# Decoder layer: squared causal attention, context mixing, quantised convolutional feed-forward

A Trainium2 kernel in raw Bass, and a series of changes to it. Each change is traced through the code, then its result is given.

The kernel runs a decoder layer over B batches: squared causal attention, a context mix with a GELU gate, and a feed-forward block with ternary weights and 8-bit activations around a three-tap convolution. Each of the five engines has its own instruction stream, with the first and last iterations peeled off a loop. In one iteration the attention of batch b is interleaved with the feed-forward of b - 1 and the projections of b + 1. Buffers such as `hs`, `cv`, `gl` and `A` have two halves used in turn, and `M` and `FB` hold the PSUM banks. Counting semaphores with a fixed increment per batch order the work of the batches, and `Chain` makes the vector engine wait for its own earlier results.

## The inputs

The reference program's inputs, by name, type and shape:

~~~text
x: float32 [8, 512, 256]
ctx_1024: float32 [8, 512, 256]
L0_attn_Wq: float32 [256, 256]
L0_attn_Wk: float32 [256, 256]
L0_attn_Wv: float32 [256, 256]
L0_attn_Wo: float32 [256, 256]
L0_ffn_w1: float32 [1024, 256]
L0_ffn_conv_w: float32 [1024, 1, 3]
L0_ffn_conv_b: float32 [1024]
L0_ffn_w2: float32 [256, 1024]
~~~

## The kernel

This version passes the check below.

~~~python
import concourse.bass as bass
from concourse import mybir
from contextlib import ExitStack
def decoder_layer(nc, x, ctx_rows, ctx_cols, w_qk, w_v, w_o, w_up, conv_w, conv_b, w_down, out):
    fp32 = mybir.dt.float32
    bf16 = mybir.dt.bfloat16
    ALU = mybir.AluOpType
    ACT = mybir.ActivationFunctionType
    AX = mybir.AxisListType
    B, L, D = x.shape
    F = w_up.shape[1]
    P = 128
    T = L // P
    KD = D // P
    NF = F // P
    HEADS, HD = 16, 16
    GROUP = 4
    GROUPS = HEADS // GROUP
    HALF = HEADS // 2
    BANK = 512
    QSCALE = float(HD) ** -0.5
    LN_EPS = 1e-5
    DEN_EPS = 1e-5
    CLIP = 1e-5
    MAGIC = 12582912.0
    PIECES = GROUP + 1
    NP = GROUPS * PIECES
    TILE_AT = [0, 640, None, 512]
    TILE2_AT = GROUP * 1024
    Q_PART = [0, 0, 1, 1, 0, 2, 1, 2]
    K_PART = [0, 1, 0, 1, 2, 0, 2, 1]
    NG = len(Q_PART)
    with ExitStack() as stack:
        def sb(name, shape, dt=fp32):
            return stack.enter_context(nc.sbuf_tensor(name, shape, dt))
        def sem(name):
            return stack.enter_context(nc.semaphore(name))
        ident = sb("ident", [P, P])
        identb = sb("identb", [P, P], bf16)
        ones = sb("ones", [P, P])
        neg_half = sb("neg_half", [P, T])
        wqk = sb("wqk", [P, KD, 2 * D])
        wv = sb("wv", [P, KD, D])
        wo = sb("wo", [P, KD, D])
        w_up_q = sb("w_up_q", [P, KD, F], bf16)
        w_dn_q = sb("w_dn_q", [P, NF, D], bf16)
        cw = sb("cw", [P, NF, 3])
        cb = sb("cb", [P, NF])
        wsum = sb("wsum", [P, 2])
        wmean = sb("wmean", [P, 2])
        wscale = sb("wscale", [P, 2])
        x_in = sb("x_in", [P, T, D])
        tok = sb("tok", [P, T, D])
        norm1T = sb("norm1T", [P, KD, L])
        parts = [sb(f"part_{n}", [P, 4, L], bf16) for n in ("high", "mid", "low")]
        rest = sb("rest", [P, 2, L])
        Qs = sb("Qs", [P, HALF, 2, L], bf16)
        Ks = sb("Ks", [P, HALF, 2, L], bf16)
        V1 = sb("V1", [P, T, HEADS, 32])
        st1, mv1, ve1, rs1 = sb("st1", [P, T, 6]), sb("mv1", [P, T, 2]), sb("ve1", [P, T]), sb("rs1", [P, T])
        x_res = sb("x_res", [P, T, D])
        A = sb("A", [P, 2, GROUP * 1280])
        oT = sb("oT", [P, GROUPS, L])
        gT = oT
        den = sb("den", [P, T, HEADS])
        rden = sb("rden", [P, T, HEADS])
        rowT = sb("rowT", [P, KD, L])
        x1 = sb("x1", [P, T, D])
        x2 = sb("x2", [P, T, D])
        ctxT = sb("ctxT", [P, KD, L])
        ctxR = sb("ctxR", [P, T, D])
        gl = sb("gl", [P, 2, L])
        st2, mv2, ve2, rs2 = sb("st2", [P, T, 6]), sb("mv2", [P, T, 2]), sb("ve2", [P, T]), sb("rs2", [P, T])
        xn3 = sb("xn3", [P, T, D])
        xq = sb("xq", [P, T, D], bf16)
        xqT = sb("xqT", [P, KD, L], bf16)
        sB = sb("sB", [P, L])
        hs = sb("hs", [P, 2, L + 2])
        cv = sb("cv", [P, 2, L])
        act_out = sb("act_out", [P, NF, L])
        w_raw = act_out[:, :, :].rearrange("p f t -> p (f t)")
        am = sb("am", [P, L])
        s2B = sB
        hq = sb("hq", [P, NF, L], bf16)
        st3, mv3, ve3, rs3 = sb("st3", [P, T, 6]), sb("mv3", [P, T, 2]), sb("ve3", [P, T]), sb("rs3", [P, T])
        mx3, sc3, sdq = sb("mx3", [P, T]), sb("sc3", [P, T]), sb("sdq", [P, T])
        mx4, sc4, sdq4 = sb("mx4", [P, T]), sb("sc4", [P, T]), sb("sdq4", [P, T])
        M = stack.enter_context(nc.psum_tensor("M", [P, 6, BANK], fp32))
        FB = stack.enter_context(nc.psum_tensor("FB", [P, 2, BANK], fp32))
        per = {}
        def psem(name, n):
            s = sem(name)
            per[name] = n
            return name, s
        w_qkv_loaded = sem("w_qkv_loaded")
        w_rest_loaded = sem("w_rest_loaded")
        waited = sem("waited")
        raw_loaded = sem("raw_loaded")
        consts_ready = sem("consts_ready")
        setup_dve = sem("setup_dve")
        wsum_ready = sem("wsum_ready")
        wtotal_ready = sem("wtotal_ready")
        weights_quantised = sem("weights_quantised")
        x_in_loaded = psem("x_in_loaded", 16)
        var1_ready = psem("var1_ready", 1)
        rstd1_ready = psem("rstd1_ready", 1)
        xn1_ready = psem("xn1_ready", 1)
        xn1T_in_psum = psem("xn1T_in_psum", KD)
        xn1T_ready = psem("xn1T_ready", KD)
        qk_in_psum = psem("qk_in_psum", 4)
        high_ready = psem("high_ready", 4)
        rest_ready = psem("rest_ready", 4)
        mid_ready = psem("mid_ready", 2)
        low_ready = psem("low_ready", 2)
        spread = psem("spread", 2 * NG * 16)
        v_in_psum = psem("v_in_psum", 2)
        v_ready = psem("v_ready", 2)
        pre_chain = psem("pre_chain", 2)
        x_res_ready = psem("x_res_ready", 16)
        ctx_loaded = psem("ctx_loaded", 32)
        scores_ready = psem("scores_ready", NP)
        squared = psem("squared", NP)
        masked = psem("masked", 3 * GROUPS)
        values_summed = psem("values_summed", GROUPS)
        oT_ready = psem("oT_ready", GROUPS)
        o_in_psum = psem("o_in_psum", T)
        o_normed = psem("o_normed", 1)
        onT_in_psum = psem("onT_in_psum", KD)
        onT_ready = psem("onT_ready", KD)
        wo_in_psum = psem("wo_in_psum", 2)
        x1_ready = psem("x1_ready", 2)
        var2_ready = psem("var2_ready", 1)
        rstd2_ready = psem("rstd2_ready", 1)
        xn2_ready = psem("xn2_ready", 1)
        xn2T_in_psum = psem("xn2T_in_psum", KD)
        xn2T_ready = psem("xn2T_ready", KD)
        h1_in_psum = psem("h1_in_psum", T)
        gelu_ready = psem("gelu_ready", T)
        gated = psem("gated", T)
        mix_in_psum = psem("mix_in_psum", 2)
        x2_ready = psem("x2_ready", 2)
        main_chain = psem("main_chain", 4)
        var3_ready = psem("var3_ready", 1)
        rstd3_ready = psem("rstd3_ready", 1)
        xq_ready = psem("xq_ready", 1)
        xqT_in_psum = psem("xqT_in_psum", 1)
        xqT_ready = psem("xqT_ready", 1)
        s_in_psum = psem("s_in_psum", 1)
        sB_ready = psem("sB_ready", 1)
        up_in_psum = psem("up_in_psum", NF)
        hs_ready = psem("hs_ready", NF)
        centre_ready = psem("centre_ready", NF)
        conv_ready = psem("conv_ready", NF)
        silu_ready = psem("silu_ready", NF)
        am_ready = psem("am_ready", 1)
        amT_in_psum = psem("amT_in_psum", 1)
        s2_ready = psem("s2_ready", 1)
        s2_in_psum = psem("s2_in_psum", 1)
        s2B_ready = psem("s2B_ready", 1)
        scaled = psem("scaled", NF)
        hq_ready = psem("hq_ready", NF // 2)
        down_in_psum = psem("down_in_psum", 2)
        out_ready = psem("out_ready", 1)
        out_stored = psem("out_stored", 16)
        ffn_chain = psem("ffn_chain", 10 + NF)
        hidden_chain = psem("hidden_chain", 5)
        def wait(eng, named, b, n):
            value = per[named[0]] * b + n
            if isinstance(value, int) and value <= 0:
                return
            eng.wait_ge(named[1], value)
        def settle(eng):
            eng.sem_inc(waited, 1)
        class Chain:
            def __init__(self, eng, named, b):
                self.eng, self.named, self.b, self.n = eng, named, b, 0
            def link(self, ins):
                self.n += 1
                ins.then_inc(self.named[1], 1)
                wait(self.eng, self.named, self.b, self.n)
            def end(self):
                assert self.n == per[self.named[0]], (self.named[0], self.n)
        def rows(dram, b):
            return dram[bass.ds(b, 1), :, :].rearrange("o (t p) d -> p (o t) d", p=P)
        block = stack.enter_context(nc.Block())
        @block.sync
        def _(sp):
            def load_x(b):
                wait(sp, xn1_ready, b, 0)
                settle(sp)
                wait(sp, x_res_ready, b, 0)
                settle(sp)
                sp.dma_start(x_in[:, :, :], rows(x, b)).then_inc(x_in_loaded[1], 16)
            def copy_x(b):
                wait(sp, x_in_loaded, b, 16)
                wait(sp, x1_ready, b, 0)
                sp.dma_start(x_res[:, :, :], x_in[:, :, :]).then_inc(x_res_ready[1], 16)
            def load_ctx(b):
                wait(sp, mix_in_psum, b, 0)
                settle(sp)
                sp.dma_start(ctxT[:, :, :], ctx_cols[bass.ds(b, 1), :, :].rearrange(
                    "o (k p) t -> p (o k) t", p=P)).then_inc(ctx_loaded[1], 16)
                sp.dma_start(ctxR[:, :, :], rows(ctx_rows, b)).then_inc(ctx_loaded[1], 16)
            def spread_side(b, side):
                dst, which = ((Qs, Q_PART), (Ks, K_PART))[side]
                wait(sp, scores_ready, b, 0)
                settle(sp)
                for part, ready, n in ((0, high_ready, 2), (1, mid_ready, 1), (2, low_ready, 1)):
                    wait(sp, ready, b, n * (side + 1))
                    for g in range(NG):
                        if which[g] == part:
                            sp.dma_start(dst[16 * g:16 * g + 16, :, :, :].rearrange("d h m t -> d (h m t)"),
                                         parts[part][:, 2 * side:2 * side + 2, :].rearrange("p m t -> p (m t)")
                                         ).then_inc(spread[1], 16)
            def store(b):
                wait(sp, out_ready, b, 1)
                settle(sp)
                sp.dma_start(rows(out, b), xn3[:, :, :]).then_inc(out_stored[1], 16)
            def iteration(b, ahead, behind):
                if ahead:
                    load_x(b + 1)
                load_ctx(b)
                if ahead:
                    spread_side(b + 1, 0)
                    copy_x(b + 1)
                    spread_side(b + 1, 1)
                if behind:
                    store(b - 1)
            load_x(0)
            sp.dma_start(wqk[:, :, :], w_qk.rearrange("(k p) n -> p k n", p=P)).then_inc(w_qkv_loaded, 16)
            sp.dma_start(wv[:, :, :], w_v.rearrange("(k p) n -> p k n", p=P)).then_inc(w_qkv_loaded, 16)
            copy_x(0)
            spread_side(0, 0)
            sp.dma_start(wo[:, :, :], w_o.rearrange("(k p) n -> p k n", p=P)).then_inc(w_rest_loaded, 16)
            spread_side(0, 1)
            sp.dma_start(cw[:, :, :], conv_w).then_inc(w_rest_loaded, 16)
            sp.dma_start(cb[:, :], conv_b).then_inc(w_rest_loaded, 16)
            sp.dma_start(w_raw[:, 0:KD * F].rearrange("p (k n) -> p k n", k=KD),
                         w_up.rearrange("(k p) n -> p k n", p=P)).then_inc(raw_loaded, 16)
            sp.dma_start(w_raw[:, KD * F:2 * KD * F].rearrange("p (f n) -> p f n", f=NF),
                         w_down.rearrange("(f p) n -> p f n", p=P)).then_inc(raw_loaded, 16)
            iteration(0, True, False)
            with sp.Fori(1, B - 1) as b:
                iteration(b, True, True)
            iteration(B - 1, False, True)
            store(B - 1)
            sp.wait_ge(out_stored[1], 16 * B)
        @block.gpsimd
        def _(pool):
            def rstd(b, var_ready, ve, rs, ready):
                wait(pool, var_ready, b, 1)
                pool.tensor_tensor(rs[:, :], ve[:, :], neg_half[:, :], ALU.pow).then_inc(ready[1], 1)
            def mask(b, g):
                a = A[:, g % 2, :]
                wait(pool, squared, b, PIECES * g + GROUP)
                settle(pool)
                first = a[:, 0:TILE2_AT].rearrange("p (h n) -> p h n", h=GROUP)[:, :, 0:P]
                pool.affine_select(out=first, in_=first, compare_op=ALU.is_ge, fill=0.0, base=0,
                                   pattern=[[0, GROUP], [1, P]], channel_multiplier=-1).then_inc(masked[1], 1)
                pair = a[:, 0:TILE2_AT].rearrange("p (h n) -> p h n", h=GROUP)[:, :, TILE_AT[3]:TILE_AT[3] + 2 * P]\
                    .rearrange("p h (j c) -> p h j c", j=2)
                pool.affine_select(out=pair, in_=pair, compare_op=ALU.is_ge, fill=0.0, base=0,
                                   pattern=[[0, GROUP], [0, 2], [1, P]], channel_multiplier=-1).then_inc(masked[1], 1)
                wait(pool, squared, b, PIECES * g + PIECES)
                settle(pool)
                second = a[:, TILE2_AT:TILE2_AT + 1024].rearrange("p (h n) -> p h n", h=GROUP)[:, :, 0:P]
                pool.affine_select(out=second, in_=second, compare_op=ALU.is_ge, fill=0.0, base=0,
                                   pattern=[[0, GROUP], [1, P]], channel_multiplier=-1).then_inc(masked[1], 1)
            def low_part(b, side):
                wait(pool, rest_ready, b, 2 * side + 2)
                wait(pool, mid_ready, b, side + 1)
                pool.tensor_tensor(parts[2][:, 2 * side:2 * side + 2, :], rest[:, :, :],
                                   parts[1][:, 2 * side:2 * side + 2, :], ALU.subtract).then_inc(low_ready[1], 1)
            def scale_hidden(b, f0, f1):
                wait(pool, s2B_ready, b, 1)
                for f in range(f0, f1):
                    pool.tensor_tensor(act_out[:, f, :], act_out[:, f, :], s2B[:, :], ALU.mult)\
                        .then_inc(scaled[1], 1)
            def iteration(b, ahead, behind):
                if behind:
                    rstd(b - 1, var3_ready, ve3, rs3, rstd3_ready)
                if ahead:
                    rstd(b + 1, var1_ready, ve1, rs1, rstd1_ready)
                for g in range(GROUPS):
                    mask(b, g)
                if ahead:
                    low_part(b + 1, 0)
                rstd(b, var2_ready, ve2, rs2, rstd2_ready)
                if ahead:
                    low_part(b + 1, 1)
                if behind:
                    scale_hidden(b - 1, 0, NF)
            pool.memset(ident[:, :], 0.0).then_inc(consts_ready, 1)
            pool.memset(ones[:, :], 1.0).then_inc(consts_ready, 1)
            pool.memset(neg_half[:, :], -0.5).then_inc(consts_ready, 1)
            pool.wait_ge(consts_ready, 3)
            pool.affine_select(out=ident[:, :], in_=ident[:, :], compare_op=ALU.not_equal, fill=1.0,
                               base=0, pattern=[[-1, P]], channel_multiplier=1).then_inc(consts_ready, 1)
            pool.memset(V1[:, :, :, HD:32], 0.0).then_inc(consts_ready, 1)
            pool.wait_ge(consts_ready, 5)
            pool.memset(V1[:, :, :, HD:HD + 1], 1.0).then_inc(consts_ready, 1)
            pool.memset(hs[:, :, 0:1], 0.0).then_inc(consts_ready, 1)
            pool.memset(hs[:, :, L + 1:L + 2], 0.0).then_inc(consts_ready, 1)
            rstd(0, var1_ready, ve1, rs1, rstd1_ready)
            low_part(0, 0)
            low_part(0, 1)
            iteration(0, True, False)
            with pool.Fori(1, B - 1) as b:
                iteration(b, True, True)
            iteration(B - 1, False, True)
            rstd(B - 1, var3_ready, ve3, rs3, rstd3_ready)
            scale_hidden(B - 1, 0, NF)
        @block.scalar
        def _(act):
            def copy_out(dst, src, ready):
                act.activation(dst, src, ACT.Copy).then_inc(ready[1], 1)
            def xn1T_copy(b):
                for k in range(KD):
                    wait(act, xn1T_in_psum, b, k + 1)
                    copy_out(norm1T[:, k, :], M[:, 4 + k, :], xn1T_ready)
            def high_part(b, m):
                wait(act, qk_in_psum, b, m + 1)
                if m % 2 == 0:
                    wait(act, spread, b, 0)
                copy_out(parts[0][:, m, :], M[:, 4 + m % 2, :], high_ready)
            def v_copy(b):
                for j in range(2):
                    wait(act, v_in_psum, b, j + 1)
                    copy_out(V1[:, 2 * j:2 * j + 2, :, 0:HD],
                             M[:, j, :].rearrange("p (t h d) -> p t h d", t=2, h=HEADS), v_ready)
            def square(b, g, n):
                p = PIECES * g + n
                wait(act, scores_ready, b, p + 1)
                if n == 0:
                    wait(act, values_summed, b, g - 1)
                act.activation(A[:, g % 2, n * 1024:(n + 1) * 1024],
                               M[:, 2 * (p % 2):2 * (p % 2) + 2, :].rearrange("p a n -> p (a n)"),
                               ACT.Square, scale=QSCALE).then_inc(squared[1], 1)
            def oT_copy(b, g):
                wait(act, values_summed, b, g + 1)
                if g == 0:
                    wait(act, mix_in_psum, b, 0)
                copy_out(oT[:, g, :], M[:, 4 + g % 2, :], oT_ready)
            def rowT_copy(b, in_psum, bank, ready):
                for k in range(KD):
                    wait(act, in_psum, b, k + 1)
                    copy_out(rowT[:, k, :], M[:, bank + k, :], ready)
            def gelu(b):
                for f in range(T):
                    wait(act, h1_in_psum, b, f + 1)
                    wait(act, gated, b, f - 1)
                    act.activation(gl[:, f % 2, :], M[:, (0, 1, 4, 5)[f], :], ACT.Gelu).then_inc(gelu_ready[1], 1)
            def xqT_copy(b):
                wait(act, xqT_in_psum, b, 1)
                copy_out(xqT[:, :, :].rearrange("p k t -> p (k t)"), FB[:, 0, :].bitcast(bf16), xqT_ready)
                wait(act, s_in_psum, b, 1)
                copy_out(sB[:, :], FB[:, 1, :], sB_ready)
            def centre_tap(b, f):
                wait(act, hs_ready, b, f + 1)
                if f >= 2:
                    wait(act, silu_ready, b, f - 1)
                act.activation(cv[:, f % 2, :], hs[:, f % 2, 1:L + 1], ACT.Identity,
                               scale=cw[:, f, 1:2], bias=cb[:, f:f + 1]).then_inc(centre_ready[1], 1)
            def silu(b, f):
                wait(act, conv_ready, b, f + 1)
                act.activation(act_out[:, f, :], cv[:, f % 2, :], ACT.Silu).then_inc(silu_ready[1], 1)
            def s2B_copy(b):
                wait(act, s2_in_psum, b, 1)
                copy_out(s2B[:, :], FB[:, 1, :], s2B_ready)
            def squares(b, g, n0=0, n1=PIECES):
                for n in range(n0, n1):
                    square(b, g, n)
            def attention(b, behind):
                squares(b, 0)
                squares(b, 1)
                if behind:
                    xqT_copy(b - 1)
                squares(b, 2, 0, 1)
                if behind:
                    centre_tap(b - 1, 0)
                squares(b, 2, 1, 2)
                if behind:
                    centre_tap(b - 1, 1)
                    silu(b - 1, 0)
                squares(b, 2, 2, 4)
                oT_copy(b, 0)
                squares(b, 2, 4)
                if behind:
                    centre_tap(b - 1, 2)
                    silu(b - 1, 1)
                squares(b, 3, 0, 1)
                if behind:
                    centre_tap(b - 1, 3)
                    silu(b - 1, 2)
                squares(b, 3, 1, 2)
                if behind:
                    centre_tap(b - 1, 4)
                    silu(b - 1, 3)
                squares(b, 3, 2, 3)
                oT_copy(b, 1)
                squares(b, 3, 3)
                if behind:
                    centre_tap(b - 1, 5)
                    silu(b - 1, 4)
                oT_copy(b, 2)
                if behind:
                    centre_tap(b - 1, 6)
                    silu(b - 1, 5)
                oT_copy(b, 3)
                if behind:
                    centre_tap(b - 1, 7)
                    silu(b - 1, 6)
                    silu(b - 1, 7)
            def iteration(b, ahead, behind):
                attention(b, behind)
                if ahead:
                    xn1T_copy(b + 1)
                    high_part(b + 1, 0)
                    high_part(b + 1, 1)
                rowT_copy(b, onT_in_psum, 0, onT_ready)
                if behind:
                    s2B_copy(b - 1)
                if ahead:
                    high_part(b + 1, 2)
                    high_part(b + 1, 3)
                    v_copy(b + 1)
                rowT_copy(b, xn2T_in_psum, 2, xn2T_ready)
                gelu(b)
            xn1T_copy(0)
            for m in range(4):
                high_part(0, m)
            v_copy(0)
            iteration(0, True, False)
            with act.Fori(1, B - 1) as b:
                iteration(b, True, True)
            iteration(B - 1, False, True)
            xqT_copy(B - 1)
            for f in range(NF):
                centre_tap(B - 1, f)
                if f >= 1:
                    silu(B - 1, f - 1)
            silu(B - 1, NF - 1)
            s2B_copy(B - 1)
        @block.vector
        def _(dve):
            def norm_stats(chain, src, st, mv, ve, var_ready):
                for t in range(T):
                    ins = dve.bn_stats(st[:, t, :], src[:, t, :])
                chain.link(ins)
                settle(dve)
                for t in range(T):
                    ins = dve.bn_aggr(mv[:, t, :], st[:, t, :])
                chain.link(ins)
                dve.tensor_scalar(ve[:, :], mv[:, :, 1], LN_EPS, None, ALU.add).then_inc(var_ready[1], 1)
            def norm_apply(dst, src, mv, rs):
                for t in range(T):
                    ins = dve.tensor_scalar(dst[:, t, :], src[:, t, :], mv[:, t, 0:1], rs[:, t:t + 1],
                                            ALU.subtract, ALU.mult)
                return ins
            def pre_stats(b):
                wait(dve, x_in_loaded, b, 16)
                chain = Chain(dve, pre_chain, b)
                norm_stats(chain, x_in, st1, mv1, ve1, var1_ready)
                chain.end()
            def pre_norm(b):
                wait(dve, rstd1_ready, b, 1)
                wait(dve, xn2T_in_psum, b, -KD)
                norm_apply(tok, x_in, mv1, rs1).then_inc(xn1_ready[1], 1)
            def split(b, side):
                for j in range(2):
                    m = 2 * side + j
                    wait(dve, high_ready, b, m + 1)
                    wait(dve, low_ready, b, side)
                    dve.tensor_tensor(rest[:, j, :], M[:, 4 + j, :], parts[0][:, m, :], ALU.subtract)\
                        .then_inc(rest_ready[1], 1)
                wait(dve, rest_ready, b, 2 * side + 2)
                dve.tensor_copy(parts[1][:, 2 * side:2 * side + 2, :], rest[:, :, :]).then_inc(mid_ready[1], 1)
            def normalise(b, chain, ahead):
                wait(dve, o_in_psum, b, T)
                z = M[:, 0:T, :].rearrange("p t (h n) -> p t h n", n=32)[:, :, :, HD]
                chain.link(dve.tensor_scalar(den[:, :, :], z, DEN_EPS, None, ALU.add))
                chain.link(dve.reciprocal(rden[:, :, :], den[:, :, :]))
                if ahead:
                    wait(dve, xn1T_in_psum, b + 1, KD)
                for t in range(T):
                    ins = dve.tensor_tensor(
                        tok[:, t, :].rearrange("p (h d) -> p h d", h=HEADS),
                        M[:, t, :].rearrange("p (h n) -> p h n", n=32)[:, :, 0:HD],
                        rden[:, t, :].unsqueeze(2).to_broadcast([P, HEADS, HD]), ALU.mult)
                ins.then_inc(o_normed[1], 1)
            def add_attention(b):
                wait(dve, x_res_ready, b, 16)
                for j in range(2):
                    wait(dve, wo_in_psum, b, j + 1)
                    dve.tensor_tensor(x1[:, 2 * j:2 * j + 2, :].rearrange("p t d -> p (t d)"), M[:, 2 + j, :],
                                      x_res[:, 2 * j:2 * j + 2, :].rearrange("p t d -> p (t d)"), ALU.add)\
                        .then_inc(x1_ready[1], 1)
            def norm2(b, chain):
                wait(dve, x1_ready, b, 2)
                norm_stats(chain, x1, st2, mv2, ve2, var2_ready)
                wait(dve, rstd2_ready, b, 1)
                wait(dve, onT_in_psum, b, KD)
                norm_apply(tok, x1, mv2, rs2).then_inc(xn2_ready[1], 1)
            def gate(b):
                for f in range(T):
                    wait(dve, gelu_ready, b, f + 1)
                    dve.tensor_tensor(gT[:, f, :], M[:, (0, 1, 4, 5)[f], :], gl[:, f % 2, :], ALU.mult)\
                        .then_inc(gated[1], 1)
            def add_mix(b):
                wait(dve, out_ready, b, 0)
                for j in range(2):
                    wait(dve, mix_in_psum, b, j + 1)
                    dve.tensor_tensor(x2[:, 2 * j:2 * j + 2, :].rearrange("p t d -> p (t d)"), M[:, 2 + j, :],
                                      x1[:, 2 * j:2 * j + 2, :].rearrange("p t d -> p (t d)"), ALU.add)\
                        .then_inc(x2_ready[1], 1)
            def ffn_stats(b, chain):
                wait(dve, x2_ready, b, 2)
                norm_stats(chain, x2, st3, mv3, ve3, var3_ready)
            def scales(chain, mx, sc, sd, w):
                chain.link(dve.tensor_scalar(mx[:, :], mx[:, :], CLIP, None, ALU.max))
                chain.link(dve.reciprocal(sc[:, :], mx[:, :]))
                chain.link(dve.tensor_scalar(sc[:, :], sc[:, :], 127.0, None, ALU.mult))
                chain.link(dve.reciprocal(sd[:, :], sc[:, :]))
                return dve.tensor_scalar(sd[:, :], sd[:, :], wmean[:, w:w + 1], None, ALU.mult)
            def quantise(b, chain):
                wait(dve, rstd3_ready, b, 1)
                wait(dve, out_stored, b, 0)
                chain.link(norm_apply(xn3, x2, mv3, rs3))
                chain.link(dve.tensor_reduce(mx3[:, :], xn3[:, :, :], AX.X, ALU.max, apply_absolute_value=True))
                chain.link(scales(chain, mx3, sc3, sdq, 0))
                for t in range(T):
                    ins = dve.tensor_scalar(xn3[:, t, :], xn3[:, t, :], sc3[:, t:t + 1], MAGIC, ALU.mult, ALU.add)
                chain.link(ins)
                dve.tensor_scalar(xq[:, :, :], xn3[:, :, :], -MAGIC, None, ALU.add).then_inc(xq_ready[1], 1)
            def up_scaled(b, f):
                wait(dve, up_in_psum, b, f + 1)
                if f == 0:
                    wait(dve, sB_ready, b, 1)
                if f >= 2:
                    wait(dve, conv_ready, b, f - 1)
                dve.tensor_tensor(hs[:, f % 2, 1:L + 1], FB[:, f % 2, :], sB[:, :], ALU.mult)\
                    .then_inc(hs_ready[1], 1)
            def side_taps(b, f, chain):
                wait(dve, centre_ready, b, f + 1)
                chain.link(dve.scalar_tensor_tensor(out=cv[:, f % 2, :], in0=hs[:, f % 2, 0:L], scalar=cw[:, f, 0:1],
                                                    in1=cv[:, f % 2, :], op0=ALU.mult, op1=ALU.add))
                dve.scalar_tensor_tensor(out=cv[:, f % 2, :], in0=hs[:, f % 2, 2:L + 2], scalar=cw[:, f, 2:3],
                                         in1=cv[:, f % 2, :], op0=ALU.mult, op1=ALU.add)\
                    .then_inc(conv_ready[1], 1)
            def ffn_conv(b, chain):
                for f in range(NF):
                    up_scaled(b, f)
                    if f >= 1:
                        side_taps(b, f - 1, chain)
                side_taps(b, NF - 1, chain)
            def hidden_max(b):
                wait(dve, silu_ready, b, NF)
                dve.tensor_reduce(am[:, :], act_out[:, :, :].rearrange("p f t -> p t f"), AX.X, ALU.max,
                                  apply_absolute_value=True).then_inc(am_ready[1], 1)
            def hidden_scales(b):
                wait(dve, amT_in_psum, b, 1)
                chain = Chain(dve, hidden_chain, b)
                chain.link(dve.tensor_reduce(mx4[:, :], FB[:, 0, :].rearrange("p (t n) -> p t n", t=T), AX.X, ALU.max))
                scales(chain, mx4, sc4, sdq4, 1).then_inc(s2_ready[1], 1)
                chain.end()
            def hidden_round(b):
                for j in range(NF // 2):
                    wait(dve, scaled, b, 2 * j + 2)
                    dve.tensor_scalar(hq[:, 2 * j:2 * j + 2, :], act_out[:, 2 * j:2 * j + 2, :], MAGIC, -MAGIC,
                                      ALU.add, ALU.add).then_inc(hq_ready[1], 1)
            def finish(b):
                for t in range(T):
                    if t % 2 == 0:
                        wait(dve, down_in_psum, b, t // 2 + 1)
                    ins = dve.scalar_tensor_tensor(out=xn3[:, t, :], in0=FB[:, t // 2, (t % 2) * D:(t % 2 + 1) * D],
                                                   scalar=sdq4[:, t:t + 1], in1=x2[:, t, :],
                                                   op0=ALU.mult, op1=ALU.add)
                ins.then_inc(out_ready[1], 1)
            def quantise_weights():
                n = [0]
                def link(ins):
                    n[0] += 1
                    ins.then_inc(setup_dve, 1)
                    dve.wait_ge(setup_dve, n[0])
                dve.wait_ge(raw_loaded, 32)
                dve.tensor_reduce(wsum[:, 0:1], w_raw[:, 0:KD * F], AX.X, ALU.add, apply_absolute_value=True)
                dve.tensor_reduce(wsum[:, 1:2], w_raw[:, KD * F:2 * KD * F], AX.X, ALU.add,
                                  apply_absolute_value=True).then_inc(wsum_ready, 1)
                dve.wait_ge(wtotal_ready, 1)
                link(dve.tensor_scalar(wmean[:, :], FB[:, 0, 0:2], 1.0 / (D * F), CLIP, ALU.mult, ALU.max))
                link(dve.reciprocal(wscale[:, :], wmean[:, :]))
                for w, q in enumerate((w_up_q[:, :, :].rearrange("p k n -> p (k n)"),
                                       w_dn_q[:, :, :].rearrange("p f n -> p (f n)"))):
                    raw = w_raw[:, w * KD * F:(w + 1) * KD * F]
                    link(dve.tensor_scalar(raw, raw, wscale[:, w:w + 1], MAGIC, ALU.mult, ALU.add))
                    link(dve.tensor_scalar(raw, raw, -MAGIC, 1.0, ALU.add, ALU.min))
                    dve.tensor_scalar(q, raw, -1.0, None, ALU.max).then_inc(weights_quantised, 1)
            def iteration(b, ahead, behind):
                main = Chain(dve, main_chain, b)
                if behind:
                    ffn = Chain(dve, ffn_chain, b - 1)
                    ffn_stats(b - 1, ffn)
                if ahead:
                    pre_stats(b + 1)
                if behind:
                    quantise(b - 1, ffn)
                if ahead:
                    pre_norm(b + 1)
                if behind:
                    ffn_conv(b - 1, ffn)
                    ffn.end()
                    hidden_max(b - 1)
                elif ahead:
                    quantise_weights()
                normalise(b, main, ahead)
                if ahead:
                    split(b + 1, 0)
                if behind:
                    hidden_scales(b - 1)
                add_attention(b)
                norm2(b, main)
                main.end()
                if ahead:
                    split(b + 1, 1)
                gate(b)
                if behind:
                    hidden_round(b - 1)
                    finish(b - 1)
                add_mix(b)
            dve.wait_ge(consts_ready, 8)
            dve.tensor_copy(identb[:, :], ident[:, :]).then_inc(consts_ready, 1)
            pre_stats(0)
            pre_norm(0)
            split(0, 0)
            split(0, 1)
            dve.wait_ge(w_rest_loaded, 16 * 3)
            iteration(0, True, False)
            with dve.Fori(1, B - 1) as b:
                iteration(b, True, True)
            iteration(B - 1, False, True)
            last = B - 1
            ffn = Chain(dve, ffn_chain, last)
            ffn_stats(last, ffn)
            quantise(last, ffn)
            ffn_conv(last, ffn)
            ffn.end()
            hidden_max(last)
            hidden_scales(last)
            hidden_round(last)
            finish(last)
        @block.tensor
        def _(pe):
            def transpose_rows(src, bank, in_psum):
                for k in range(KD):
                    for t in range(T):
                        ins = pe.transpose(M[:, bank + k, t * P:(t + 1) * P], src[:, t, k * P:(k + 1) * P], ident[:, :])
                    ins.then_inc(in_psum[1], 1)
            def product(dst, pairs):
                for n, (lhsT, rhs) in enumerate(pairs):
                    ins = pe.matmul(dst, lhsT, rhs, start=(n == 0), stop=(n == len(pairs) - 1))
                return ins
            def xn1T(b):
                wait(pe, xn1_ready, b, 1)
                wait(pe, oT_ready, b, 0)
                transpose_rows(tok, 4, xn1T_in_psum)
            def qk(b, m):
                wait(pe, xn1T_ready, b, KD)
                wait(pe, rest_ready, b, m - 1)
                product(M[:, 4 + m % 2, :], [(wqk[:, k, m * P:(m + 1) * P], norm1T[:, k, :]) for k in range(KD)])\
                    .then_inc(qk_in_psum[1], 1)
            def v(b):
                wait(pe, onT_ready, b, 0)
                for j in range(2):
                    for t in (2 * j, 2 * j + 1):
                        ins = product(M[:, j, (t % 2) * D:(t % 2 + 1) * D],
                                      [(norm1T[:, k, t * P:(t + 1) * P], wv[:, k, :]) for k in range(KD)])
                    ins.then_inc(v_in_psum[1], 1)
            def scores(b, g):
                for n in range(PIECES):
                    p = PIECES * g + n
                    if p == 0:
                        wait(pe, spread, b, per["spread"])
                        wait(pe, v_ready, b, 2)
                        wait(pe, gated, b, 0)
                    elif p == 1:
                        wait(pe, x2_ready, b, 0)
                    else:
                        wait(pe, squared, b, p - 1)
                    lo = 2 * (p % 2)
                    if n < GROUP:
                        h = GROUP * g + n
                        q, k = Qs[:, h % HALF, h // HALF, :], Ks[:, h % HALF, h // HALF, :]
                        for j in (0, 1, 3):
                            at = TILE_AT[j]
                            ins = pe.matmul(M[:, lo + at // BANK, at % BANK:at % BANK + L - j * P],
                                            k[:, j * P:(j + 1) * P], q[:, j * P:L], start=True, stop=True)
                    else:
                        for a in range(GROUP):
                            h = GROUP * g + a
                            q, k = Qs[:, h % HALF, h // HALF, :], Ks[:, h % HALF, h // HALF, :]
                            at = a * 256
                            ins = pe.matmul(M[:, lo + at // BANK, at % BANK:at % BANK + 256],
                                            k[:, 2 * P:3 * P], q[:, 2 * P:L], start=True, stop=True)
                    ins.then_inc(scores_ready[1], 1)
            def values(b, g):
                wait(pe, masked, b, 3 * g + 3)
                if g < 2:
                    wait(pe, gated, b, 0)
                    wait(pe, rest_ready, b, 4)
                    wait(pe, v_ready, b, 2)
                else:
                    wait(pe, oT_ready, b, g - 1)
                for j in range(T):
                    for a in range(GROUP):
                        at = a * 1024 + TILE_AT[j] if j != 2 else TILE2_AT + a * 256
                        ins = pe.matmul(M[32 * a:32 * a + 32, 4 + g % 2, j * P:L], V1[:, j, GROUP * g + a, :],
                                        A[:, g % 2, at:at + L - j * P], start=(j == 0), stop=(j == T - 1))
                ins.then_inc(values_summed[1], 1)
            def o_rows(b):
                wait(pe, squared, b, NP)
                wait(pe, oT_ready, b, GROUPS)
                for t in range(T):
                    for g in range(GROUPS):
                        ins = pe.transpose(M[:, t, g * P:(g + 1) * P], oT[:, g, t * P:(t + 1) * P], ident[:, :])
                    ins.then_inc(o_in_psum[1], 1)
            def onT(b):
                wait(pe, o_normed, b, 1)
                transpose_rows(tok, 0, onT_in_psum)
            def token_product(bank, lhs, rhs, n, in_psum):
                for j in range(2):
                    for t in (2 * j, 2 * j + 1):
                        ins = product(M[:, bank + j, (t % 2) * D:(t % 2 + 1) * D],
                                      [(lhs[:, k, t * P:(t + 1) * P], rhs[:, k, :]) for k in range(n)])
                    ins.then_inc(in_psum[1], 1)
            def wo_product(b):
                wait(pe, onT_ready, b, KD)
                token_product(2, rowT, wo, KD, wo_in_psum)
            def xn2T(b):
                wait(pe, xn2_ready, b, 1)
                transpose_rows(tok, 2, xn2T_in_psum)
            def context_up(b, ahead):
                wait(pe, ctx_loaded, b, 32)
                wait(pe, xn2T_ready, b, KD)
                for f, bank in enumerate((0, 1, 4, 5)):
                    if f == 0 and ahead:
                        wait(pe, v_ready, b + 1, 2)
                    if f == 2 and ahead:
                        wait(pe, rest_ready, b + 1, 4)
                    product(M[:, bank, :], [(ctxT[:, k, f * P:(f + 1) * P], rowT[:, k, :]) for k in range(KD)])\
                        .then_inc(h1_in_psum[1], 1)
            def context_down(b):
                wait(pe, gated, b, T)
                token_product(2, gT, ctxR, T, mix_in_psum)
            def xqT_and_scales(b):
                wait(pe, xq_ready, b, 1)
                wait(pe, out_ready, b, 0)
                xqT_ps = FB[:, 0, :].bitcast(bf16)
                for k in range(KD):
                    for t in range(T):
                        ins = pe.transpose(xqT_ps[:, k * L + t * P:k * L + (t + 1) * P],
                                           xq[:, t, k * P:(k + 1) * P], identb[:, :])
                ins.then_inc(xqT_in_psum[1], 1)
                spread_scales(sdq).then_inc(s_in_psum[1], 1)
            def spread_scales(s):
                for t in range(T):
                    ins = pe.transpose(FB[:, 1, t * P:(t + 1) * P], s[:, t:t + 1].to_broadcast([P, P]), ident[:, :])
                return ins
            def ffn_up(b, f):
                if f == 0:
                    wait(pe, xqT_ready, b, 1)
                if f == 1:
                    wait(pe, sB_ready, b, 1)
                if f >= 2:
                    wait(pe, hs_ready, b, f - 1)
                product(FB[:, f % 2, :], [(w_up_q[:, k, f * P:(f + 1) * P], xqT[:, k, :]) for k in range(KD)])\
                    .then_inc(up_in_psum[1], 1)
            def hidden_max_rows(b):
                wait(pe, am_ready, b, 1)
                wait(pe, hs_ready, b, NF)
                for t in range(T):
                    ins = pe.transpose(FB[:, 0, t * P:(t + 1) * P], am[:, t * P:(t + 1) * P], ident[:, :])
                ins.then_inc(amT_in_psum[1], 1)
            def hidden_scales(b):
                wait(pe, s2_ready, b, 1)
                spread_scales(sc4).then_inc(s2_in_psum[1], 1)
            def ffn_down(b):
                wait(pe, s2B_ready, b, 1)
                wait(pe, hq_ready, b, NF // 2)
                for j in range(2):
                    for t in (2 * j, 2 * j + 1):
                        ins = product(FB[:, j, (t % 2) * D:(t % 2 + 1) * D],
                                      [(hq[:, f, t * P:(t + 1) * P], w_dn_q[:, f, :]) for f in range(NF)])
                    ins.then_inc(down_in_psum[1], 1)
            def weights_total():
                pe.wait_ge(wsum_ready, 1)
                pe.matmul(FB[:, 0, 0:2], ones[:, :], wsum[:, :], start=True, stop=True).then_inc(wtotal_ready, 1)
            def attention(b, behind):
                ups = iter(range(NF if behind else 0))
                def up(n):
                    for _ in range(n):
                        f = next(ups, None)
                        if f is not None:
                            ffn_up(b - 1, f)
                scores(b, 0)
                scores(b, 1)
                if behind:
                    xqT_and_scales(b - 1)
                values(b, 0)
                up(2)
                scores(b, 2)
                up(1)
                values(b, 1)
                up(2)
                scores(b, 3)
                up(1)
                values(b, 2)
                up(1)
                values(b, 3)
                up(1)
                if not behind:
                    weights_total()
            def iteration(b, ahead, behind):
                attention(b, behind)
                o_rows(b)
                if ahead:
                    xn1T(b + 1)
                    qk(b + 1, 0)
                    qk(b + 1, 1)
                onT(b)
                wo_product(b)
                if behind:
                    hidden_max_rows(b - 1)
                if ahead:
                    qk(b + 1, 2)
                    qk(b + 1, 3)
                if behind:
                    hidden_scales(b - 1)
                if ahead:
                    v(b + 1)
                xn2T(b)
                context_up(b, ahead)
                if behind:
                    ffn_down(b - 1)
                context_down(b)
            pe.wait_ge(consts_ready, 9)
            pe.wait_ge(w_qkv_loaded, 16 * 2)
            xn1T(0)
            for m in range(4):
                qk(0, m)
            v(0)
            pe.wait_ge(w_rest_loaded, 16 * 3)
            iteration(0, True, False)
            pe.wait_ge(weights_quantised, 2)
            with pe.Fori(1, B - 1) as b:
                iteration(b, True, True)
            iteration(B - 1, False, True)
            xqT_and_scales(B - 1)
            for f in range(NF):
                ffn_up(B - 1, f)
            hidden_max_rows(B - 1)
            hidden_scales(B - 1)
            ffn_down(B - 1)
def kernel(**inputs):
    import numpy as np
    import concourse.bacc as bacc
    from concourse.bass_utils import run_bass_kernel_spmd
    a = {n: np.asarray(v) for n, v in inputs.items()}
    D = a["x"].shape[2]
    H = 16
    P = 128
    def dims_outside_heads(w):
        return w.reshape(D, 2, H // 2, D // H).transpose(0, 1, 3, 2).reshape(D, D)
    conv_w = a["L0_ffn_conv_w"]
    arrays = {
        "x": a["x"],
        "ctx_rows": a["ctx_1024"],
        "ctx_cols": a["ctx_1024"].transpose(0, 2, 1),
        "w_qk": np.concatenate([dims_outside_heads(a["L0_attn_Wq"]), dims_outside_heads(a["L0_attn_Wk"])], axis=1),
        "w_v": a["L0_attn_Wv"],
        "w_o": a["L0_attn_Wo"],
        "w_up": a["L0_ffn_w1"].T,
        "conv_w": conv_w.reshape(-1, P, 3).transpose(1, 0, 2),
        "conv_b": a["L0_ffn_conv_b"].reshape(-1, P).T,
        "w_down": a["L0_ffn_w2"].T,
    }
    arrays = {n: np.ascontiguousarray(v) for n, v in arrays.items()}
    nc = bacc.Bacc("TRN2", target_bir_lowering=False, num_devices=1)
    args = [nc.dram_tensor(n, v.shape, mybir.dt.from_np(v.dtype), kind="ExternalInput").ap()
            for n, v in arrays.items()]
    out = nc.dram_tensor("out", a["x"].shape, mybir.dt.from_np(a["x"].dtype), kind="ExternalOutput").ap()
    decoder_layer(nc, *args, out)
    return run_bass_kernel_spmd(nc, [arrays], core_ids=[0]).results[0]["out"]
~~~

## The check

Each version is built for the chip and then run in the instruction-level simulator with its race detector on. The run must end, and the outputs must be finite and agree with the reference within bounds. A version can fail by a data race (a PSUM bank conflict among them), a semaphore race, a deadlock, NaN or inf, wrong values, a read of memory that it has not written, or a refusal by the build. The simulator fills memory that was never written with NaN and refuses most reads of bytes that still belong to an earlier tile.

## Change 1, to the kernel above

~~~diff
--- before.py
+++ after.py
@@ -94,7 +94,6 @@
             return name, s
         w_qkv_loaded = sem("w_qkv_loaded")
         w_rest_loaded = sem("w_rest_loaded")
-        waited = sem("waited")
         raw_loaded = sem("raw_loaded")
         consts_ready = sem("consts_ready")
         setup_dve = sem("setup_dve")
@@ -170,7 +169,7 @@
                 return
             eng.wait_ge(named[1], value)
         def settle(eng):
-            eng.sem_inc(waited, 1)
+            eng.wait_ge(consts_ready, 1)
         class Chain:
             def __init__(self, eng, named, b):
                 self.eng, self.named, self.b, self.n = eng, named, b, 0
@@ -187,7 +186,6 @@
         def _(sp):
             def load_x(b):
                 wait(sp, xn1_ready, b, 0)
-                settle(sp)
                 wait(sp, x_res_ready, b, 0)
                 settle(sp)
                 sp.dma_start(x_in[:, :, :], rows(x, b)).then_inc(x_in_loaded[1], 16)
@@ -204,7 +202,6 @@
             def spread_side(b, side):
                 dst, which = ((Qs, Q_PART), (Ks, K_PART))[side]
                 wait(sp, scores_ready, b, 0)
-                settle(sp)
                 for part, ready, n in ((0, high_ready, 2), (1, mid_ready, 1), (2, low_ready, 1)):
                     wait(sp, ready, b, n * (side + 1))
                     for g in range(NG):
@@ -252,8 +249,8 @@
                 pool.tensor_tensor(rs[:, :], ve[:, :], neg_half[:, :], ALU.pow).then_inc(ready[1], 1)
             def mask(b, g):
                 a = A[:, g % 2, :]
+                settle(pool)
                 wait(pool, squared, b, PIECES * g + GROUP)
-                settle(pool)
                 first = a[:, 0:TILE2_AT].rearrange("p (h n) -> p h n", h=GROUP)[:, :, 0:P]
                 pool.affine_select(out=first, in_=first, compare_op=ALU.is_ge, fill=0.0, base=0,
                                    pattern=[[0, GROUP], [1, P]], channel_multiplier=-1).then_inc(masked[1], 1)
@@ -261,8 +258,8 @@
                     .rearrange("p h (j c) -> p h j c", j=2)
                 pool.affine_select(out=pair, in_=pair, compare_op=ALU.is_ge, fill=0.0, base=0,
                                    pattern=[[0, GROUP], [0, 2], [1, P]], channel_multiplier=-1).then_inc(masked[1], 1)
+                settle(pool)
                 wait(pool, squared, b, PIECES * g + PIECES)
-                settle(pool)
                 second = a[:, TILE2_AT:TILE2_AT + 1024].rearrange("p (h n) -> p h n", h=GROUP)[:, :, 0:P]
                 pool.affine_select(out=second, in_=second, compare_op=ALU.is_ge, fill=0.0, base=0,
                                    pattern=[[0, GROUP], [1, P]], channel_multiplier=-1).then_inc(masked[1], 1)
@@ -357,8 +354,6 @@
                 copy_out(sB[:, :], FB[:, 1, :], sB_ready)
             def centre_tap(b, f):
                 wait(act, hs_ready, b, f + 1)
-                if f >= 2:
-                    wait(act, silu_ready, b, f - 1)
                 act.activation(cv[:, f % 2, :], hs[:, f % 2, 1:L + 1], ACT.Identity,
                                scale=cw[:, f, 1:2], bias=cb[:, f:f + 1]).then_inc(centre_ready[1], 1)
             def silu(b, f):
@@ -446,8 +441,8 @@
             def norm_stats(chain, src, st, mv, ve, var_ready):
                 for t in range(T):
                     ins = dve.bn_stats(st[:, t, :], src[:, t, :])
+                settle(dve)
                 chain.link(ins)
-                settle(dve)
                 for t in range(T):
                     ins = dve.bn_aggr(mv[:, t, :], st[:, t, :])
                 chain.link(ins)
@@ -507,7 +502,6 @@
                     dve.tensor_tensor(gT[:, f, :], M[:, (0, 1, 4, 5)[f], :], gl[:, f % 2, :], ALU.mult)\
                         .then_inc(gated[1], 1)
             def add_mix(b):
-                wait(dve, out_ready, b, 0)
                 for j in range(2):
                     wait(dve, mix_in_psum, b, j + 1)
                     dve.tensor_tensor(x2[:, 2 * j:2 * j + 2, :].rearrange("p t d -> p (t d)"), M[:, 2 + j, :],
@@ -537,7 +531,7 @@
                 if f == 0:
                     wait(dve, sB_ready, b, 1)
                 if f >= 2:
-                    wait(dve, conv_ready, b, f - 1)
+                    wait(dve, centre_ready, b, f - 1)
                 dve.tensor_tensor(hs[:, f % 2, 1:L + 1], FB[:, f % 2, :], sB[:, :], ALU.mult)\
                     .then_inc(hs_ready[1], 1)
             def side_taps(b, f, chain):
~~~

The change turns `settle` into a wait on `consts_ready`, moves or drops several calls, deletes the `silu_ready` and `out_ready` waits in `centre_tap` and `add_mix`, and makes `up_scaled` wait on `centre_ready`. Two things are to be checked: whether every read of `hs`, `cv` and `x2` ends before its overwrite, and whether each wait still holds the instruction behind it where `settle` moved or went.

`up_scaled(f)` rewrites `hs[:, f % 2, 1:L + 1]`, which `centre_tap(f - 2)` and both taps of `side_taps(f - 2)` read. Count f - 1 on `centre_ready` covers the centre tap, and `chain.link` waits for the first side tap. The second reads `hs[:, f % 2, 2:L + 2]` and signals `conv_ready`, which no vector wait reads any more. At f = 3 the second tap of `side_taps(1)` is issued directly before `up_scaled(3)`, which waits for `up_in_psum` at 4 and `centre_ready` at 2. `ffn_up(3)` needs `hs_ready` at 2 and stands behind `values(b, 1)`; neither passes through that tap. The write to `hs` is unordered against its read.

`cv` and `x2` are left open too, but are met later: `centre_tap(3)` waits for `hs_ready` from `up_scaled(3)`, and `add_mix` comes after the whole `ffn_conv`.

`settle` is now satisfied by the first memset on gpsimd. Where it moved or went, each wait still stands ahead of its instruction. The break is the tap's read of `hs`.

Verdict: it fails with a data race.

Result: the version failed with a data race.

~~~text
RaceCondition: Single-core race (core 0)
WRITE(hs) without proper synchronization with prior op READ(hs) which is DVE instruction #120, but this WRITE is only synchronized with DVE instructions through #119.
Prior Instruction I-1172 : DVE TensorScalarPtr wait:S[ffn_chain]>=R[DVE_tmp_1169] out=[dt.float32@cv_set+512:[[1024, 128], [1, 512]]] in=[dt.float32@hs_set+516:[[1028, 128], [1, 512]], dt.float32@cw_set+5:[[24, 128], [1, 1]], dt.float32@cv_set+512:[[1024, 128], [1, 512]]] op0=AluOpType.mult reverse0=False op1=AluOpType.add reverse1=False apply_transpose=False is_tensor_scalar_addr=False is_scalar_tensor_tensor=True is_tensor_tensor_scan=False negate_second_output=False  update:S[conv_ready]++1
[cut]
~~~

## Change 2, to the kernel above

~~~diff
--- before.py
+++ after.py
@@ -537,7 +537,7 @@
                 if f == 0:
                     wait(dve, sB_ready, b, 1)
                 if f >= 2:
-                    wait(dve, conv_ready, b, f - 1)
+                    wait(dve, centre_ready, b, f - 1)
                 dve.tensor_tensor(hs[:, f % 2, 1:L + 1], FB[:, f % 2, :], sB[:, :], ALU.mult)\
                     .then_inc(hs_ready[1], 1)
             def side_taps(b, f, chain):
~~~

The change makes `up_scaled` wait on `centre_ready` instead of `conv_ready` before it overwrites a half of `hs`. Two things are to be checked: whether the count f - 1 on `centre_ready` shows that `centre_tap(f - 2)` has read that half of `hs`, and whether both reads of it in `side_taps(f - 2)` are ordered before the write.

`centre_tap` reads `hs[:, f % 2, 1:L + 1]` on the scalar engine and increments `centre_ready` once per block, 8 per batch. Count f - 1 means that blocks 0 to f - 2 are done, so the read by `centre_tap(f - 2)` is over.

The other two reads are the vector engine's. The first tap of `side_taps(f - 2)` goes through `chain.link`, which waits for it. The second reads `hs[:, f % 2, 2:L + 2]` and signals `conv_ready`, which no vector wait now reads. At f = 2 inside an iteration a longer path covers it: `ffn_up(2)` follows `scores(b, 2)`, whose last piece waits for 13 squares, and the 13th stands behind `silu(0)`, which waited for `conv_ready`. At f = 3, the one wait of `ffn_up(3)` is `hs_ready` at 2, and nothing queued ahead of it passes through `side_taps(1)`, so `up_in_psum` at 4 and `centre_ready` at 2 can hold while the second tap of `side_taps(1)`, issued directly before, still reads. The VectorE page of the Trainium skill calls the drain between operations no data-visibility fence. The write races with that read.

Verdict: it fails with a data race.

Result: the version failed with a data race.

~~~text
RaceCondition: Single-core race (core 0)
WRITE(hs) without proper synchronization with prior op READ(hs) which is DVE instruction #120, but this WRITE is only synchronized with DVE instructions through #119.
Prior Instruction I-1199 : DVE TensorScalarPtr wait:S[ffn_chain]>=R[DVE_tmp_1196] out=[dt.float32@cv_set+512:[[1024, 128], [1, 512]]] in=[dt.float32@hs_set+516:[[1028, 128], [1, 512]], dt.float32@cw_set+5:[[24, 128], [1, 1]], dt.float32@cv_set+512:[[1024, 128], [1, 512]]] op0=AluOpType.mult reverse0=False op1=AluOpType.add reverse1=False apply_transpose=False is_tensor_scalar_addr=False is_scalar_tensor_tensor=True is_tensor_tensor_scan=False negate_second_output=False  update:S[conv_ready]++1
[cut]
~~~

## Change 3, to the kernel above

~~~diff
--- before.py
+++ after.py
@@ -753,7 +753,6 @@
                 token_product(2, gT, ctxR, T, mix_in_psum)
             def xqT_and_scales(b):
                 wait(pe, xq_ready, b, 1)
-                wait(pe, out_ready, b, 0)
                 xqT_ps = FB[:, 0, :].bitcast(bf16)
                 for k in range(KD):
                     for t in range(T):
~~~

The change removes the tensor engine's wait on `out_ready` from `xqT_and_scales`, which leaves `xq_ready` as its only wait. Two things are to be checked: whether `xq_ready` for b can be signalled only after `finish(b - 1)` has read both banks of `FB`, and whether the scalar engine's read of `FB` bank 1 in `s2B_copy(b - 1)` is over before `spread_scales` writes that bank.

`xq_ready` is incremented by the last instruction of `quantise(b)`. Before its first write, `quantise(b)` passes `wait(dve, out_stored, b, 0)`, a count of 16b, which needs the full 16 of `store(b - 1)`. The sync engine issues that store behind `wait(sp, out_ready, b, 1)` with b - 1 for b, so `out_ready` has reached b. The b-th increment hangs on the t = 3 instruction of `finish(b - 1)`, the last reader of `FB` there. The path `finish(b - 1)`, `out_ready`, `out_stored`, `xq_ready` thus orders both banks before the transposes of batch b. For batch 0 the removed wait had the value 0 and held nothing.

`s2B_copy(b - 1)` reads `FB[:, 1, :]` and increments `s2B_ready`. The tensor engine itself waits for that count, `wait(pe, s2B_ready, b, 1)`, in `ffn_down(b - 1)`. It issues `ffn_down(b - 1)` in iteration b and `xqT_and_scales(b)` after that iteration, so the scalar read is over before `spread_scales` writes bank 1.

Verdict: it passes the check.

Result: the version passed the check.

## Change 4, to the kernel above

~~~diff
--- before.py
+++ after.py
@@ -507,7 +507,6 @@
                     dve.tensor_tensor(gT[:, f, :], M[:, (0, 1, 4, 5)[f], :], gl[:, f % 2, :], ALU.mult)\
                         .then_inc(gated[1], 1)
             def add_mix(b):
-                wait(dve, out_ready, b, 0)
                 for j in range(2):
                     wait(dve, mix_in_psum, b, j + 1)
                     dve.tensor_tensor(x2[:, 2 * j:2 * j + 2, :].rearrange("p t d -> p (t d)"), M[:, 2 + j, :],
~~~

The change removes the vector engine's wait on `out_ready` from `add_mix`, which writes the `x2` that `finish` of the previous batch reads. Two things are to be checked: whether the reads of `x2` in `finish(b - 1)` are ordered before the writes in `add_mix(b)`, and whether the reads of `x2` in `ffn_stats(b - 1)` and `quantise(b - 1)` are over by then.

In iteration b the vector engine issues `finish(b - 1)` and then `add_mix(b)`. The four instructions of `finish` read `x2[:, t, :]` for t = 0 to 3, and the last one increments `out_ready`. The first write of `add_mix` covers `x2[:, 0:2, :]`, which t = 0 and t = 1 read. It now waits only for `mix_in_psum` at 2b + 1. That count comes from `context_down(b)`, issued by the tensor engine after `ffn_down(b - 1)`, which had waited for `hq_ready`. It therefore reaches back to `hidden_round(b - 1)`, the vector work just ahead of `finish`, and no further. `down_in_psum` starts `finish` and says nothing of its end. At b = 1 the t = 0 read of `finish(0)` and the write to `x2` share only a queue, and issue order is not completion.

`ffn_stats(b - 1)` links its `bn_stats` and `quantise(b - 1)` links `norm_apply(xn3, x2, mv3, rs3)`. Both links wait on `ffn_chain` early in iteration b, so those reads are over. The write races with the reads in `finish`.

Verdict: it fails with a data race.

Result: the version failed with a data race.

~~~text
RaceCondition: Single-core race (core 0)
WRITE(x2) without proper synchronization with prior op READ(x2) which is DVE instruction #180, but this WRITE is only synchronized with DVE instructions through #179.
Prior Instruction I-1386 : DVE TensorScalarPtr wait:S[down_in_psum]>=R[DVE_tmp_1383] out=[dt.float32@xn3_set:[[1024, 128], [1, 256]]] in=[dt.float32@FB_set:[[1024, 128], [1, 256]], dt.float32@sdq4_set:[[4, 128], [1, 1]], dt.float32@x2_set:[[1024, 128], [1, 256]]] op0=AluOpType.mult reverse0=False op1=AluOpType.add reverse1=False apply_transpose=False is_tensor_scalar_addr=False is_scalar_tensor_tensor=True is_tensor_tensor_scan=False negate_second_output=False 
[cut]
~~~

## Change 5, to the kernel above

~~~diff
--- before.py
+++ after.py
@@ -357,8 +357,6 @@
                 copy_out(sB[:, :], FB[:, 1, :], sB_ready)
             def centre_tap(b, f):
                 wait(act, hs_ready, b, f + 1)
-                if f >= 2:
-                    wait(act, silu_ready, b, f - 1)
                 act.activation(cv[:, f % 2, :], hs[:, f % 2, 1:L + 1], ACT.Identity,
                                scale=cw[:, f, 1:2], bias=cb[:, f:f + 1]).then_inc(centre_ready[1], 1)
             def silu(b, f):
@@ -507,7 +505,6 @@
                     dve.tensor_tensor(gT[:, f, :], M[:, (0, 1, 4, 5)[f], :], gl[:, f % 2, :], ALU.mult)\
                         .then_inc(gated[1], 1)
             def add_mix(b):
-                wait(dve, out_ready, b, 0)
                 for j in range(2):
                     wait(dve, mix_in_psum, b, j + 1)
                     dve.tensor_tensor(x2[:, 2 * j:2 * j + 2, :].rearrange("p t d -> p (t d)"), M[:, 2 + j, :],
@@ -537,7 +534,7 @@
                 if f == 0:
                     wait(dve, sB_ready, b, 1)
                 if f >= 2:
-                    wait(dve, conv_ready, b, f - 1)
+                    wait(dve, centre_ready, b, f - 1)
                 dve.tensor_tensor(hs[:, f % 2, 1:L + 1], FB[:, f % 2, :], sB[:, :], ALU.mult)\
                     .then_inc(hs_ready[1], 1)
             def side_taps(b, f, chain):
~~~

The change deletes the `silu_ready` wait in `centre_tap` and the `out_ready` wait in `add_mix`, and makes `up_scaled` wait on `centre_ready` instead of `conv_ready`. Two things are to be checked: whether `silu(f - 2)` and `side_taps(f - 2)` are done with their halves of `cv` and `hs` before the overwrites, and whether `finish(b - 1)` has read `x2` before `add_mix(b)` writes it.

`silu(f - 2)` reads `cv[:, f % 2, :]`, and `centre_tap(f)` rewrites it holding only for `hs_ready` at f + 1. At f = 3 nothing shows that `silu(1)` is over, so `cv` is open. `centre_tap(3)` cannot start, however, before `up_scaled(3)` has signalled `hs_ready` a fourth time, and `up_scaled(3)` already breaks on `hs`. It writes `hs[:, 1, 1:L + 1]` behind `up_in_psum` at 4 and `centre_ready` at 2. The second tap of `side_taps(1)`, issued directly before it, reads `hs[:, 1, 2:L + 2]` and signals `conv_ready`, which no vector wait now reads. `centre_ready` at 2 covers `centre_tap(1)`, the chain covers the first tap, and `ffn_up(3)` asks for `hs_ready` at 2. None of these includes the second tap, so write and read are unordered.

`finish(b - 1)` reads `x2` just before `add_mix(b)` writes it, and `mix_in_psum` says nothing of that read: a third fault. It is met later, since `add_mix(b)` follows all of `ffn_conv(b - 1)` in the vector engine's order.

Verdict: it fails with a data race.

Result: the version failed with a data race.

~~~text
RaceCondition: Single-core race (core 0)
WRITE(hs) without proper synchronization with prior op READ(hs) which is DVE instruction #120, but this WRITE is only synchronized with DVE instructions through #119.
Prior Instruction I-1181 : DVE TensorScalarPtr wait:S[ffn_chain]>=R[DVE_tmp_1178] out=[dt.float32@cv_set+512:[[1024, 128], [1, 512]]] in=[dt.float32@hs_set+516:[[1028, 128], [1, 512]], dt.float32@cw_set+5:[[24, 128], [1, 1]], dt.float32@cv_set+512:[[1024, 128], [1, 512]]] op0=AluOpType.mult reverse0=False op1=AluOpType.add reverse1=False apply_transpose=False is_tensor_scalar_addr=False is_scalar_tensor_tensor=True is_tensor_tensor_scan=False negate_second_output=False  update:S[conv_ready]++1
[cut]
~~~

## Change 6, to the kernel above

~~~diff
--- before.py
+++ after.py
@@ -170,7 +170,7 @@
                 return
             eng.wait_ge(named[1], value)
         def settle(eng):
-            eng.sem_inc(waited, 1)
+            eng.wait_ge(consts_ready, 1)
         class Chain:
             def __init__(self, eng, named, b):
                 self.eng, self.named, self.b, self.n = eng, named, b, 0
@@ -187,7 +187,6 @@
         def _(sp):
             def load_x(b):
                 wait(sp, xn1_ready, b, 0)
-                settle(sp)
                 wait(sp, x_res_ready, b, 0)
                 settle(sp)
                 sp.dma_start(x_in[:, :, :], rows(x, b)).then_inc(x_in_loaded[1], 16)
~~~

The change makes `settle` wait for `consts_ready` at 1 instead of incrementing `waited`, and drops the call between the two waits of `load_x`. Two things are to be checked: whether `consts_ready` reaches 1 without depending on any engine that calls `settle` before then, and whether the DMA into `x_in` is still held by both `xn1_ready` and `x_res_ready`.

The first instruction on gpsimd is `pool.memset(ident[:, :], 0.0).then_inc(consts_ready, 1)`, with no wait ahead of it, so `consts_ready` reaches 1 whatever the other engines do. `settle` is called by sync, gpsimd and vector. Gpsimd first calls it in `mask`, behind its own constants. The vector engine first calls it in `pre_stats(0)`, behind `dve.wait_ge(consts_ready, 8)`. The sync engine first calls it in `load_x(0)`, where it waits for that one memset. No circle closes, and since `consts_ready` only grows, every later call passes.

`load_x(b)` now issues `wait(sp, xn1_ready, b, 0)`, `wait(sp, x_res_ready, b, 0)`, the wait in `settle`, and then the DMA. All stand in one sequencer stream, so the DMA is dispatched only after all have passed. `xn1_ready` at b means that `pre_norm(b - 1)` has read `x_in`. `x_res_ready` at 16b means that the copy of batch b - 1 out of `x_in` has landed. For b = 0 both values are 0 and nothing precedes. No `wait_ge` names `waited`, so its lost increments hold up nothing.

Verdict: it passes the check.

Result: the version passed the check.

## Change 7, on top of change 6

~~~diff
--- before.py
+++ after.py
@@ -94,7 +94,6 @@
             return name, s
         w_qkv_loaded = sem("w_qkv_loaded")
         w_rest_loaded = sem("w_rest_loaded")
-        waited = sem("waited")
         raw_loaded = sem("raw_loaded")
         consts_ready = sem("consts_ready")
         setup_dve = sem("setup_dve")
@@ -203,7 +202,6 @@
             def spread_side(b, side):
                 dst, which = ((Qs, Q_PART), (Ks, K_PART))[side]
                 wait(sp, scores_ready, b, 0)
-                settle(sp)
                 for part, ready, n in ((0, high_ready, 2), (1, mid_ready, 1), (2, low_ready, 1)):
                     wait(sp, ready, b, n * (side + 1))
                     for g in range(NG):
@@ -251,8 +249,8 @@
                 pool.tensor_tensor(rs[:, :], ve[:, :], neg_half[:, :], ALU.pow).then_inc(ready[1], 1)
             def mask(b, g):
                 a = A[:, g % 2, :]
+                settle(pool)
                 wait(pool, squared, b, PIECES * g + GROUP)
-                settle(pool)
                 first = a[:, 0:TILE2_AT].rearrange("p (h n) -> p h n", h=GROUP)[:, :, 0:P]
                 pool.affine_select(out=first, in_=first, compare_op=ALU.is_ge, fill=0.0, base=0,
                                    pattern=[[0, GROUP], [1, P]], channel_multiplier=-1).then_inc(masked[1], 1)
@@ -260,8 +258,8 @@
                     .rearrange("p h (j c) -> p h j c", j=2)
                 pool.affine_select(out=pair, in_=pair, compare_op=ALU.is_ge, fill=0.0, base=0,
                                    pattern=[[0, GROUP], [0, 2], [1, P]], channel_multiplier=-1).then_inc(masked[1], 1)
+                settle(pool)
                 wait(pool, squared, b, PIECES * g + PIECES)
-                settle(pool)
                 second = a[:, TILE2_AT:TILE2_AT + 1024].rearrange("p (h n) -> p h n", h=GROUP)[:, :, 0:P]
                 pool.affine_select(out=second, in_=second, compare_op=ALU.is_ge, fill=0.0, base=0,
                                    pattern=[[0, GROUP], [1, P]], channel_multiplier=-1).then_inc(masked[1], 1)
@@ -356,8 +354,6 @@
                 copy_out(sB[:, :], FB[:, 1, :], sB_ready)
             def centre_tap(b, f):
                 wait(act, hs_ready, b, f + 1)
-                if f >= 2:
-                    wait(act, silu_ready, b, f - 1)
                 act.activation(cv[:, f % 2, :], hs[:, f % 2, 1:L + 1], ACT.Identity,
                                scale=cw[:, f, 1:2], bias=cb[:, f:f + 1]).then_inc(centre_ready[1], 1)
             def silu(b, f):
@@ -445,8 +441,8 @@
             def norm_stats(chain, src, st, mv, ve, var_ready):
                 for t in range(T):
                     ins = dve.bn_stats(st[:, t, :], src[:, t, :])
+                settle(dve)
                 chain.link(ins)
-                settle(dve)
                 for t in range(T):
                     ins = dve.bn_aggr(mv[:, t, :], st[:, t, :])
                 chain.link(ins)
~~~

The change deletes the semaphore `waited`, drops `settle` from `spread_side`, moves it ahead of the waits in `mask` and of the first link in `norm_stats`, and deletes the `silu_ready` wait in `centre_tap`. Two things are to be checked: whether `silu(f - 2)` has read its half of `cv` before `centre_tap(f)` writes it, and whether `squared` and the chain still hold `affine_select` and `bn_aggr`.

`silu(f - 2)` reads `cv[:, f % 2, :]` and signals `silu_ready`; `centre_tap(f)` rewrites that half on the same engine and now waits only for `hs_ready` at f + 1. In the interleaved attention the scalar engine issues `centre_tap(2)`, `silu(1)`, the first square of group 3, then `centre_tap(3)`. `hs_ready` at 4 comes from `up_scaled(3)`, which waited for `conv_ready` at 2 and `up_in_psum` at 4. `conv_ready` at 2 is what lets `silu(1)` start, not its end. The square between waits for `scores_ready` at 16, and that piece of `scores` needed 14 squares, all issued before `silu(1)`. The ScalarE page of the Trainium skill measures back-to-back ACTIVATEs overlapping by about 93 ns, so queue order is not completion. The write to `cv[:, 1, :]` is unordered against the read in `silu(1)`.

In `mask` the `squared` waits, 5g + 4 and 5g + 5, still stand directly ahead of the first and the third `affine_select`, and the second follows the first. In `norm_stats` the link still waits for the last `bn_stats` before `bn_aggr`. Those hold; `cv` does not.

Verdict: it fails with a data race.

Result: the version failed with a data race.

~~~text
RaceCondition: Single-core race (core 0)
WRITE(cv) without proper synchronization with prior op READ(cv) which is Activation instruction #71, but this WRITE is only synchronized with Activation instructions through #67.
Prior Instruction I-621 : ACT Activation wait:S[conv_ready]>=R[Activation_tmp_593] out=[dt.float32@act_out_set+512:[[4096, 128], [1, 512]]] in=[dt.float32@cv_set+512:[[1024, 128], [1, 512]], 0, 1, 0] func=ActivationFunctionType.Silu  update:S[silu_ready]++1
Current Instruction I-632 : ACT Activation wait:S[hs_ready]>=R[Activation_tmp_629] out=[dt.float32@cv_set+512:[[1024, 128], [1, 512]]] in=[dt.float32@hs_set+515:[[1028, 128], [1, 512]], dt.float32@cb_set+3:[[8, 128], [1, 1]], dt.float32@cw_set+10:[[24, 128], [1, 1]], 0] func=ActivationFunctionType.Identity  update:S[centre_ready]++1
~~~
